# A change to a kernel

A Trainium2 kernel in Tile for eight cores. Each change is traced through the code before it is run; then its result is given, and at the end why.

## The inputs

From the reference program:

~~~python
kernel_name = 'mk_recurrent_d2_jaxref_r8_aeaab0'
~~~

The reference program's inputs, by name, type and shape, before any split over the cores:

~~~text
L0_attn_hidden_states: bfloat16 [2, 512, 256]
L0_attn_Wq: bfloat16 [256, 256]
L0_attn_Wk: bfloat16 [256, 64]
L0_attn_Wv: bfloat16 [256, 64]
L0_attn_Wo: bfloat16 [256, 256]
L0_ffn_w_gate_up: bfloat16 [2048, 256]
L0_ffn_w_down: bfloat16 [256, 1024]
L1_attn_W_in: bfloat16 [768, 256]
L1_attn_b_in: bfloat16 [768]
L1_attn_W_out: bfloat16 [256, 256]
L1_attn_b_out: bfloat16 [256]
L1_ffn_router_w: bfloat16 [256, 8]
L1_ffn_gate_w: bfloat16 [8, 256, 512]
L1_ffn_up_w: bfloat16 [8, 256, 512]
L1_ffn_down_w: bfloat16 [8, 512, 256]
~~~

## The kernel

This version passes the check below.

~~~python
import numpy as np
import ml_dtypes
from concourse import mybir
import concourse.bass as bass
BF = mybir.dt.bfloat16
F32 = mybir.dt.float32
F16 = mybir.dt.float16
U32 = mybir.dt.uint32
ALU = mybir.AluOpType
AX = mybir.AxisListType
ACTF = mybir.ActivationFunctionType
ENG = mybir.EngineType
THETA = 10000.0
def input_shard_spec():
    return {"L0_attn_hidden_states": ("core_a", None, None)}
def _tables():
    f0 = 1.0 / THETA ** (np.arange(0, 8, 2, dtype=np.float32) / 8.0)
    pos = np.arange(512, dtype=np.float32)
    ang = pos[:, None] * np.repeat(f0, 2)[None, :]
    sg8 = np.where(np.arange(8) % 2 == 0, -1.0, 1.0)[None, :]
    cs0 = np.concatenate([np.cos(ang), np.ones((512, 8)), np.sin(ang) * sg8], axis=1).astype(np.float32)
    f1 = 1.0 / THETA ** (np.arange(0, 128, 2, dtype=np.float32) / 128.0)
    a1 = pos[:, None] * np.repeat(f1, 2)[None, :]
    c1, s1 = np.cos(a1), np.sin(a1) * np.where(np.arange(128) % 2 == 0, -1.0, 1.0)[None, :]
    own = np.zeros((8, 128, 4 * 128 + 8), np.float32)
    for r in range(8):
        t = slice((r % 4) * 128, (r % 4) * 128 + 128)
        own[r, :, 0:128] = c1[t].T
        own[r, :, 128:256] = s1[t].T
        own[r, :, 256:384] = c1[t]
        own[r, :, 384:512] = s1[t]
        own[r, :, 512 + (r // 4) * 4: 516 + (r // 4) * 4] = 1.0
    cst = np.zeros((128, 128 + 8), np.float32)
    cst[:, 0:128] = np.eye(128)
    cst[:, 128:136] = np.arange(8)[None, :]
    bf = ml_dtypes.bfloat16
    return cs0, own.reshape(8 * 128, 520).astype(bf), cst.astype(bf)
def kernel(tc, ins, outs):
    nc = tc.nc
    V, A, G, T, S = nc.vector, nc.scalar, nc.gpsimd, nc.tensor, nc.sync
    cs0_np, own_np, cst_np = _tables()
    cs0_d = nc.inline_tensor(cs0_np, name="cs0_tab")
    own_d = nc.inline_tensor(own_np, name="own_tab")
    cst_d = nc.inline_tensor(cst_np, name="cst_tab")
    x = ins["L0_attn_hidden_states"][:, :, :].rearrange("b s d -> (b s) d")
    out = outs[0]
    with tc.sbuf_pool(name="c", bufs=1) as cp, tc.sbuf_pool(name="w", bufs=2) as wp, \
            tc.psum_pool(name="ps", bufs=1) as pp, \
            tc.manual_schedule(engines={ENG.PE, ENG.Activation, ENG.DVE, ENG.Pool, ENG.SP}):
        bank = {"S": 4, "T": 3, "mo": 1}
        def ps(tag, shape, dt=F32):
            return pp.tile(shape, dt, name=tag, tag=tag, bufs=bank[tag])
        pidp = T.partition_id()
        dum = cp.tile([128, 8], F32, name="dum")
        V.memset(dum[:], 0.0)
        A.activation(dum[:, 0:4], dum[:, 4:8], ACTF.Exp)
        xb = cp.tile([128, 4, 256], BF, name="xb")
        S.dma_start(out=xb[:], in_=x.rearrange("(a p) d -> p a d", p=128))
        xT = cp.tile([128, 2, 512], BF, name="xT")
        S.dma_start_transpose(out=xT[:], in_=x)
        wkv = cp.tile([128, 2, 160], BF, name="wkv")
        wq = cp.tile([128, 2, 384], BF, name="wq")
        A.dma_start(out=wkv[:, :, 0:64], in_=ins["L0_attn_Wk"].rearrange("(k p) c -> p k c", p=128))
        A.dma_start(out=wkv[:, :, 96:160], in_=ins["L0_attn_Wv"].rearrange("(k p) c -> p k c", p=128))
        A.dma_start(out=wq[:, :, 0:256], in_=ins["L0_attn_Wq"].rearrange("(k p) c -> p k c", p=128))
        cst = cp.tile([128, 136], BF, name="cst")
        S.dma_start(out=cst[:], in_=cst_d[:, :])
        rpk = cp.tile([128, 4, 24], F32, name="rpk")
        S.dma_start(out=rpk[:], in_=cs0_d[:, :].rearrange("(a p) c -> p a c", p=128))
        wguT = cp.tile([128, 2, 2048], BF, name="wguT")
        wgu = ins["L0_ffn_w_gate_up"]
        for c in range(2):
            for g in (0, 1024):
                S.dma_start_transpose(out=wguT[:, :, g + c * 512:g + c * 512 + 512], in_=wgu[g + c * 512:g + c * 512 + 512, :])
        wdT = cp.tile([128, 8, 256], BF, name="wdT")
        S.dma_start_transpose(out=wdT[:], in_=ins["L0_ffn_w_down"][:, :])
        winT = cp.tile([128, 2, 768], BF, name="winT")
        S.dma_start_transpose(out=winT[:], in_=ins["L1_attn_W_in"][:, :])
        woT = cp.tile([128, 2, 256], BF, name="woT")
        S.dma_start_transpose(out=woT[:], in_=ins["L1_attn_W_out"][:, :])
        wo = cp.tile([128, 2, 256], BF, name="wo")
        S.dma_start(out=wo[:], in_=ins["L0_attn_Wo"].rearrange("(k p) c -> p k c", p=128))
        bpad = cp.tile([1, 1024 + 128], BF, name="bpad")
        S.dma_start(out=bpad[0:1, 0:768], in_=ins["L1_attn_b_in"].rearrange("(o n) -> o n", o=1))
        S.dma_start(out=bpad[0:1, 768:1024], in_=ins["L1_attn_b_out"].rearrange("(o n) -> o n", o=1))
        rw = cp.tile([128, 2, 8], BF, name="rw")
        S.dma_start(out=rw[:], in_=ins["L1_ffn_router_w"].rearrange("(k p) e -> p k e", p=128))
        pids = S.partition_id()
        own = cp.tile([128, 520], BF, name="own")
        S.dma_start(out=own[:], in_=own_d[bass.ds(pids * 128, 128), :])
        gw = [cp.tile([128, 2, 512], BF, name=f"gw{e}") for e in range(8)]
        uw = [cp.tile([128, 2, 512], BF, name=f"uw{e}") for e in range(8)]
        dw = [cp.tile([128, 4, 256], BF, name=f"dw{e}") for e in range(8)]
        for e in range(8):
            S.dma_start(out=gw[e][:], in_=ins["L1_ffn_gate_w"][e].rearrange("(k p) i -> p k i", p=128))
            S.dma_start(out=uw[e][:], in_=ins["L1_ffn_up_w"][e].rearrange("(k p) i -> p k i", p=128))
            S.dma_start(out=dw[e][:], in_=ins["L1_ffn_down_w"][e].rearrange("(k p) i -> p k i", p=128))
        idb = cst[:, 0:128]
        meanw = cp.tile([128, 128], BF, name="meanw")
        V.memset(meanw[:], 1.0 / 256)
        zz = cp.tile([128, 512], BF, name="zz")
        V.memset(zz[:], 1.0)
        onesb = cp.tile([1, 128], BF, name="onesb")
        V.memset(onesb[:], 1.0)
        mhalf = cp.tile([128, 4], F32, name="mhalf")
        V.memset(mhalf[:], -0.5)
        kx = cp.tile([128, 16, 64], BF, name="kx")
        V.memset(kx[:], 0.0)
        V.memset(kx[:, :, 48:49], 1.0)
        negm = cp.tile([128, 8, 128], BF, name="negm")
        V.memset(negm[:], 0.0)
        qx = cp.tile([128, 2, 4, 2, 64], BF, name="qx")
        G.memset(qx[:], 0.0)
        ve = cp.tile([128, 4, 4, 33], BF, name="ve")
        G.memset(ve[:], 1.0)
        pidv = V.partition_id()
        own_v = pidv % 4
        def warm(n, tag):
            wt = ps(tag, [128, 512])
            for _ in range(n):
                T.matmul(wt[:], lhsT=meanw[:], rhs=zz[:], start=True, stop=True)
        warm(6, "S")
        for w, lo, n in ((wkv, 64, 4), (wq, 256, 16)):
            for o in range(2):
                G.tensor_copy(w[:, :, lo + o:lo + n * 8:2].rearrange("p k (h d) -> p k h d", d=4),
                              w[:, :, 0:n * 16].rearrange("p k (h d) -> p k h d", d=16)[:, :, :, 1 - o:8:2])
        ssq = cp.tile([128, 4], F32, name="ssq")
        for i in range(4):
            sqd = wp.tile([128, 256], BF, name=f"sqd{i % 2}")
            if i % 2:
                A.activation(sqd[:], xb[:, i, :], ACTF.Square, scale=1.0 / 16, accum_out=ssq[:, i:i + 1])
            else:
                V.scalar_tensor_tensor(out=sqd[:], in0=xb[:, i, :], scalar=1.0 / 256, in1=xb[:, i, :], op0=ALU.mult, op1=ALU.mult, accum_out=ssq[:, i:i + 1])
        xo = cp.tile([128, 256], BF, name="xo")
        V.tensor_copy(xo[:].unsqueeze(1), xb[:, bass.ds(own_v, 1), :])
        mps = ps("mo", [128, 4])
        for i in range(4):
            for k in range(2):
                T.matmul(mps[:, i:i + 1], lhsT=xT[:, k, i * 128:(i + 1) * 128], rhs=meanw[:, 0:1], start=k == 0, stop=k == 1)
        csk = ps("S", [128, 160])
        for k in range(2):
            T.matmul(csk[:], lhsT=meanw[:], rhs=wkv[:, k, :], start=k == 0, stop=k == 1)
        kvp = [ps("T", [128, 2, 160]) for _ in range(2)]
        for i in range(4):
            for k in range(2):
                T.matmul(kvp[i // 2][:, i % 2, :], lhsT=xT[:, k, i * 128:(i + 1) * 128], rhs=wkv[:, k, :], start=k == 0, stop=k == 1)
        csq = ps("S", [128, 384])
        for k in range(2):
            T.matmul(csq[:], lhsT=meanw[:], rhs=wq[:, k, :], start=k == 0, stop=k == 1)
        qps = ps("S", [128, 384])
        for k in range(2):
            T.matmul(qps[:], lhsT=xT[:, k, bass.ds((pidp % 4) * 128, 128)], rhs=wq[:, k, :], start=k == 0, stop=k == 1)
        warm(8, "S")
        cs = cp.tile([128, 160], F32, name="cs")
        A.activation(cs[:], csk[:], ACTF.Copy, scale=256.0)
        cq = cp.tile([128, 384], F32, name="cq")
        A.activation(cq[:], csq[:], ACTF.Copy, scale=256.0)
        sc = cp.tile([128, 4, 2], F32, name="sc")
        rs, nmr = sc[:, :, 0], sc[:, :, 1]
        nm = cp.tile([128, 4], F32, name="nm")
        V.tensor_scalar(out=nm[:], in0=mps[:], scalar1=-1.0, scalar2=None, op0=ALU.mult)
        m2 = cp.tile([128, 4], F32, name="m2")
        V.scalar_tensor_tensor(out=m2[:], in0=nm[:], scalar=-1.0, in1=nm[:], op0=ALU.mult, op1=ALU.mult)
        var = cp.tile([128, 4], F32, name="var")
        V.scalar_tensor_tensor(out=var[:], in0=ssq[:], scalar=1e-5, in1=m2[:], op0=ALU.add, op1=ALU.add)
        G.tensor_tensor(out=rs, in0=var[:], in1=mhalf[:], op=ALU.pow)
        nmo = cp.tile([128, 1], F32, name="nmo")
        V.tensor_copy(nmo[:], nm[:, bass.ds(own_v, 1)])
        kvu = cp.tile([128, 4, 96], F32, name="kvu")
        def fold(i):
            V.scalar_tensor_tensor(out=kvu[:, i, :], in0=cs[:, 0:96], scalar=nm[:, i:i + 1], in1=kvp[i // 2][:, i % 2, 0:96], op0=ALU.mult, op1=ALU.add)
        fold(0)
        fold(1)
        fold(2)
        V.tensor_tensor(out=nmr, in0=nm[:], in1=rs, op=ALU.mult)
        fold(3)
        own2 = cp.tile([128, 2], F32, name="own2")
        V.tensor_copy(own2[:].unsqueeze(1), sc[:, bass.ds(own_v, 1), :])
        rk = cp.tile([128, 4, 24], F32, name="rk")
        V.tensor_tensor(out=rk[:], in0=rpk[:], in1=rs.unsqueeze(2).broadcast_to([128, 4, 24]), op=ALU.mult)
        xn = cp.tile([128, 256], F32, name="xn")
        xh = cp.tile([128, 2, 256], BF, name="xh")
        G.tensor_scalar(out=xn[:], in0=xo[:], scalar1=own2[:, 0:1], scalar2=own2[:, 1:2], op0=ALU.mult, op1=ALU.add)
        A.activation(xh[:, 0, :], xo[:], ACTF.Identity, scale=own2[:, 0:1], bias=own2[:, 1:2])
        G.tensor_tensor(out=xh[:, 1, :], in0=xn[:], in1=xh[:, 0, :], op=ALU.subtract)
        xhT = cp.tile([128, 4, 128], BF, name="xhT")
        xhp = ps("mo", [128, 4, 128], BF)
        for u in range(2):
            for k in range(2):
                T.transpose(xhp[:, u * 2 + k, :], xh[:, u, k * 128:(k + 1) * 128], idb)
        vr = cp.tile([128, 4, 64], F32, name="vr")
        for i in range(4):
            A.activation(vr[:, i, :], kvp[i // 2][:, i % 2, 96:160], ACTF.Copy, scale=sc[:, i, 0:1])
        kn = cp.tile([128, 4, 4, 16], F32, name="kn")
        ks = cp.tile([128, 4, 4, 8], F32, name="ks")
        qn = cp.tile([128, 16, 16], F32, name="qn")
        qs = cp.tile([128, 16, 8], F32, name="qs")
        qu = cp.tile([128, 384], F32, name="qu")
        rq = cp.tile([128, 24], F32, name="rq")
        knf = kn[:].rearrange("p t v d -> p (t v) d")
        qxf = qx[:].rearrange("p a j u c -> p (a j) (u c)")
        qv = [qn[:, vp * 8:vp * 8 + 8, :].rearrange("p (u j) d -> p j u d", u=2) for vp in range(2)]
        V.tensor_tensor(out=kn[:], in0=kvu[:, :, 0:64].rearrange("p t (v d) -> p t v d", d=16), in1=rk[:, :, 0:16].unsqueeze(2).broadcast_to([128, 4, 4, 16]), op=ALU.mult)
        V.tensor_tensor(out=ks[:], in0=kvu[:, :, 64:96].rearrange("p t (v d) -> p t v d", d=8), in1=rk[:, :, 16:24].unsqueeze(2).broadcast_to([128, 4, 4, 8]), op=ALU.mult)
        V.tensor_scalar(out=rq[:].unsqueeze(1), in0=rk[:, bass.ds(own_v, 1), :], scalar1=0.25, scalar2=None, op0=ALU.mult)
        V.tensor_tensor(out=kn[:, :, :, 0:8], in0=kn[:, :, :, 0:8], in1=ks[:], op=ALU.add)
        V.scalar_tensor_tensor(out=qu[:], in0=cq[:], scalar=nmo[:], in1=qps[:], op0=ALU.mult, op1=ALU.add)
        A.copy(kx[:, :, 0:16], knf)
        A.copy(xhT[:], xhp[:])
        G.tensor_copy(kx[:, :, 16:32], kx[:, :, 0:16])
        V.tensor_tensor(out=qn[:], in0=qu[:, 0:256].rearrange("p (h d) -> p h d", d=16), in1=rq[:, 0:16].unsqueeze(1).broadcast_to([128, 16, 16]), op=ALU.mult)
        V.tensor_tensor(out=qs[:], in0=qu[:, 256:384].rearrange("p (h d) -> p h d", d=8), in1=rq[:, 16:24].unsqueeze(1).broadcast_to([128, 16, 8]), op=ALU.mult)
        V.tensor_tensor(out=kx[:, :, 32:48], in0=knf, in1=kx[:, :, 0:16], op=ALU.subtract)
        for vp in range(2):
            hs = slice(vp * 8, vp * 8 + 8)
            V.tensor_tensor(out=qn[:, hs, 0:8], in0=qn[:, hs, 0:8], in1=qs[:, hs, :], op=ALU.add)
        V.tensor_copy(qx[:, 0, :, :, 0:16], qv[0])
        A.copy(qx[:, 0, :, :, 32:48], qv[0])
        A.copy(qx[:, 1, :, :, 0:16], qv[1])
        A.copy(qx[:, 1, :, :, 32:48], qv[1])
        for vp in range(2):
            V.tensor_tensor(out=qx[:, vp, :, :, 16:32], in0=qv[vp], in1=qx[:, vp, :, :, 0:16], op=ALU.subtract)
        vn = cp.tile([128, 4, 64], F32, name="vn")
        G.tensor_tensor(out=vn[:], in0=cs[:, 96:160].unsqueeze(1).broadcast_to([128, 4, 64]), in1=nmr.unsqueeze(2).broadcast_to([128, 4, 64]), op=ALU.mult)
        G.tensor_tensor(out=vn[:], in0=vn[:], in1=vr[:], op=ALU.add)
        vv = vn[:].rearrange("p t (v d) -> p t v d", v=4)
        G.tensor_copy(ve[:, :, :, 0:16], vv)
        G.tensor_tensor(out=ve[:, :, :, 16:32], in0=vv, in1=ve[:, :, :, 0:16], op=ALU.subtract)
        h0 = cp.tile([128, 2, 8, 128], BF, name="h0")
        fg, fth = {}, {}
        def ffn(c, part=None):
            if part != 1:
                fg[c] = ps("T", [128, 4, 128])
            for s in range(4):
                if part is not None and s // 2 != part:
                    continue
                o = (s // 2) * 1024 + (c * 2 + s % 2) * 128
                for u in range(4):
                    T.matmul(fg[c][:, s, :], lhsT=wguT[:, u % 2, o:o + 128], rhs=xhT[:, u, :], start=u == 0, stop=u == 3)
        def ffn_act(c):
            th = wp.tile([128, 2, 128], F32, name="th", bufs=4)
            A.activation(th[:], fg[c][:, 0:2, :], ACTF.Tanh, scale=0.5)
            gs = wp.tile([128, 2, 128], F32, name="gs", bufs=4)
            A.copy(gs[:], fg[c][:, 0:2, :])
            fth[c] = th, gs
        def ffn_mul(c):
            th, gs = fth[c]
            V.scalar_tensor_tensor(out=th[:], in0=th[:], scalar=1.0, in1=fg[c][:, 2:4, :], op0=ALU.add, op1=ALU.mult)
            hf = wp.tile([128, 2, 128], F32, name="hf")
            G.tensor_tensor(out=hf[:], in0=th[:], in1=gs[:], op=ALU.mult)
            cc = slice(c * 2, c * 2 + 2)
            G.tensor_copy(h0[:, 0, cc, :], hf[:])
            G.tensor_tensor(out=h0[:, 1, cc, :], in0=hf[:], in1=h0[:, 0, cc, :], op=ALU.subtract)
        kT = cp.tile([128, 2, 512], BF, name="kT")
        kxf = kx[:].rearrange("p (t v) c -> p t (v c)", v=4)
        qT = cp.tile([128, 8, 128], BF, name="qT")
        q2 = cp.tile([128, 8, 128], BF, name="q2")
        atT = cp.tile([128, 2, 2, 128], BF, name="atT")
        rc = cp.tile([128, 16], F32, name="rc")
        af = cp.tile([128, 16, 16], F32, name="af")
        ah = cp.tile([128, 2, 2, 128], BF, name="ah")
        sS, opsT, pT = {}, {}, {}
        mo = [None]
        def strip(u):
            return slice(64 * u, 64 * u + 64)
        def kTr(vp, cp_):
            ktp = ps("S", [128, 512], BF)
            for t in range(4):
                T.transpose(ktp[:, t * 128:(t + 1) * 128], kxf[:, t, vp * 128:(vp + 1) * 128], idb)
            cp_(kT[:, vp, :], ktp[:])
        def qTr(vp):
            qtp = ps("S", [128, 4, 128], BF)
            for j in range(4):
                T.transpose(qtp[:, j, :], qxf[:, vp * 4 + j, :], idb)
            V.tensor_copy(qT[:, vp * 4:vp * 4 + 4, :], qtp[:])
        def Smm(w):
            if w > 7:
                return
            for u in range(2):
                sS[w, u] = ps("S", [128, 512])
                T.matmul(sS[w, u][:], lhsT=qT[strip(u), w, :], rhs=kT[strip(u), w // 4, :], start=True, stop=True, tile_position=(64 * u, 0))
        def mx(w, u):
            if w > 7:
                return
            V.tensor_reduce(out=negm[:, w, 64 * u + 48:64 * u + 49], in_=sS[w, u][:], axis=AX.X, op=ALU.max, negate=True)
        def aug(w):
            if w > 7:
                return
            if mo[0] is None:
                mo[0] = ps("mo", [128, 512])
            mp = mo[0][:, 384:512]
            T.matmul(mp, lhsT=idb, rhs=qT[:, w, :], start=True, stop=False)
            T.matmul(mp, lhsT=negm[:, w, :], rhs=idb, start=False, stop=True)
            A.copy(q2[:, w, :], mp)
        sT = {}
        def st(w):
            if w > 7:
                return
            sT[w] = [ps("T", [128, 4, 128]) for _ in range(2)]
            for t in range(4):
                for u in range(2):
                    T.matmul(sT[w][u][:, t, :], lhsT=kT[strip(u), w // 4, t * 128:(t + 1) * 128], rhs=q2[strip(u), w, :], start=True, stop=True, tile_position=(64 * u, 0))
        def ex(w, u):
            pT[w, u] = wp.tile([128, 4, 128], F16, name="pT", tag="pT", bufs=6)
            A.activation(pT[w, u][:], sT[w][u][:], ACTF.Exp)
        def pv(w):
            if w < 0:
                return
            vp, j = w // 4, w % 4
            if j == 0:
                opsT[vp] = mo[0][:, 0:264].rearrange("p (h c) -> p h c", c=33)
            for u in range(2):
                for t in range(4):
                    T.matmul(opsT[vp][:, u * 4 + j, :], lhsT=pT[w, u][:, t, :], rhs=ve[:, t, vp * 2 + u, :], start=t == 0, stop=t == 3)
        def norm(vp):
            o = opsT[vp]
            hs = slice(vp * 8, vp * 8 + 8)
            V.reciprocal(rc[:, hs], o[:, :, 32])
            V.tensor_reduce(out=af[:, hs, :], in_=o[:, :, 0:32].rearrange("p h (s d) -> p h d s", s=2), axis=AX.X, op=ALU.add)
            E = V if vp else G
            E.tensor_tensor(out=af[:, hs, :], in0=af[:, hs, :], in1=rc[:, hs].unsqueeze(2).broadcast_to([128, 8, 16]), op=ALU.mult)
            avf = af[:, hs, :].rearrange("p h d -> p (h d)")
            E.tensor_copy(ah[:, vp, 0, :], avf)
            E.tensor_tensor(out=ah[:, vp, 1, :], in0=avf, in1=ah[:, vp, 0, :], op=ALU.subtract)
        def normT(vp):
            tp = ps("S", [128, 2, 128], BF)
            for u in range(2):
                T.transpose(tp[:, u, :], ah[:, vp, u, :], idb)
            (V.tensor_copy if vp else A.copy)(atT[:, vp], tp[:])
        f0 = [None]
        def down(c):
            if c == 0:
                f0[0] = ps("S", [128, 256])
            for b in (c * 2, c * 2 + 1):
                for u in range(2):
                    T.matmul(f0[0][:], lhsT=h0[:, u, b, :], rhs=wdT[:, b, :], start=u + b == 0, stop=u == 1 and b == 7)
        ffn(0)
        kTr(0, A.copy)
        ffn_act(0)
        ffn(1)
        qTr(0)
        ffn(2, 0)
        Smm(0)
        ffn(2, 1)
        ffn_act(1)
        ffn_act(2)
        ffn_mul(0)
        mx(0, 0)
        Smm(1)
        ffn(3, 0)
        mx(0, 1)
        aug(0)
        ffn_mul(1)
        ffn_mul(2)
        ffn(3, 1)
        mx(1, 0)
        mx(1, 1)
        st(0)
        kTr(1, V.tensor_copy)
        qTr(1)
        Smm(2)
        ffn_act(3)
        ffn_mul(3)
        for w in range(8):
            mx(w + 2, 0)
            mx(w + 2, 1)
            ex(w, 0)
            pv(w - 1)
            aug(w + 1)
            Smm(w + 3)
            st(w + 1)
            ex(w, 1)
            if w == 4:
                norm(0)
            if w == 5:
                down(0)
            if w == 6:
                normT(0)
                down(1)
                down(2)
        down(3)
        pv(7)
        A.activation(dum[:, 0:4], dum[:, 4:8], ACTF.Silu)
        norm(1)
        s0 = ps("S", [128, 256])
        for u in range(2):
            T.matmul(s0[:], lhsT=atT[:, 0, u, :], rhs=wo[:, 0, :], start=u == 0, stop=False)
        g0 = cp.tile([128, 256], F32, name="g0")
        A.activation(g0[:], f0[0][:], ACTF.Silu, scale=0.5)
        normT(1)
        for u in range(2):
            T.matmul(s0[:], lhsT=atT[:, 1, u, :], rhs=wo[:, 1, :], start=False, stop=u == 1)
        x1 = cp.tile([128, 256], F32, name="x1")
        V.tensor_tensor(out=x1[:], in0=s0[:], in1=g0[:], op=ALU.mult)
        V.tensor_tensor(out=x1[:], in0=x1[:], in1=xo[:], op=ALU.add)
        st1 = cp.tile([128, 6], F32, name="st1")
        mv1 = cp.tile([128, 2], F32, name="mv1")
        rs1 = cp.tile([128, 1], F32, name="rs1")
        V.bn_stats(out=st1[:], in_=x1[:])
        V.bn_aggr(out=mv1[:], in_=st1[:])
        V.tensor_scalar(out=rs1[:], in0=mv1[:, 1:2], scalar1=1e-5, scalar2=None, op0=ALU.add)
        G.tensor_tensor(out=rs1[:], in0=rs1[:], in1=mhalf[:, 0:1], op=ALU.pow)
        xn1 = cp.tile([128, 256], BF, name="xn1")
        V.tensor_scalar(out=xn1[:], in0=x1[:], scalar1=mv1[:, 0:1], scalar2=rs1[:], op0=ALU.subtract, op1=ALU.mult)
        t1 = ps("S", [128, 2, 128], BF)
        for k in range(2):
            T.transpose(t1[:, k, :], xn1[:, k * 128:(k + 1) * 128], idb)
        x1T = cp.tile([128, 2, 128], BF, name="x1T")
        A.copy(x1T[:], t1[:])
        xnf = cp.tile([128, 256], F32, name="xnf")
        V.tensor_scalar(out=xnf[:], in0=x1[:], scalar1=mv1[:, 0:1], scalar2=rs1[:], op0=ALU.subtract, op1=ALU.mult)
        xl1 = cp.tile([128, 256], BF, name="xl1")
        V.tensor_tensor(out=xl1[:], in0=xnf[:], in1=xn1[:], op=ALU.subtract)
        l1T = cp.tile([128, 2, 128], BF, name="l1T")
        acc = cp.tile([128, 256], F32, name="acc")
        mk = cp.tile([128, 8], F32, name="mk")
        gps, ups, hhs = {}, {}, {}
        def GU(e):
            gps[e], ups[e] = ps("S", [128, 4, 128]), ps("T", [128, 4, 128])
            for p, w in ((gps[e], gw[e]), (ups[e], uw[e])):
                for b in range(4):
                    for k in range(2):
                        T.matmul(p[:, b, :], lhsT=w[:, k, b * 128:(b + 1) * 128], rhs=x1T[:, k, :], start=k == 0, stop=k == 1)
            sg = wp.tile([128, 4, 128], BF, name="sg1")
            A.activation(sg[:], gps[e][:], ACTF.Silu)
            hhs[e] = wp.tile([128, 4, 128], BF, name="hh")
            V.tensor_tensor(out=hhs[e][:], in0=ups[e][:], in1=sg[:], op=ALU.mult)
        dop = {}
        def D(e):
            dop[e] = ps("S", [128, 256])
            for b in range(4):
                T.matmul(dop[e][:], lhsT=hhs[e][:, b, :], rhs=dw[e][:, b, :], start=b == 0, stop=b == 3)
        def ACC(e):
            if e == 0:
                V.tensor_scalar(out=acc[:], in0=dop[e][:], scalar1=mk[:, 0:1], scalar2=None, op0=ALU.mult)
            else:
                V.scalar_tensor_tensor(out=acc[:], in0=dop[e][:], scalar=mk[:, e:e + 1], in1=acc[:], op0=ALU.mult, op1=ALU.add)
        GU(0)
        t2 = ps("T", [128, 2, 128], BF)
        for k in range(2):
            T.transpose(t2[:, k, :], xl1[:, k * 128:(k + 1) * 128], idb)
        V.tensor_copy(l1T[:], t2[:])
        kv = ps("mo", [128, 512])
        for k in range(2):
            T.matmul(kv[:], lhsT=x1T[:, k, :], rhs=winT[:, k, 256:768], start=k == 0, stop=False)
        T.matmul(kv[:], lhsT=onesb[:], rhs=bpad[0:1, 256:768], start=False, stop=True)
        lg = ps("T", [128, 8])
        for u, z in enumerate((x1T, l1T)):
            for k in range(2):
                T.matmul(lg[:], lhsT=z[:, k, :], rhs=rw[:, k, :], start=u + k == 0, stop=u + k == 2)
        lgs = cp.tile([128, 8], F32, name="lgs")
        V.tensor_copy(lgs[:], lg[:])
        mxv = cp.tile([128, 8], F32, name="mxv")
        V.max(out=mxv[:], in_=lgs[:])
        mi = cp.tile([128, 8], U32, name="mi")
        V.max_index(out=mi[:], in_max=mxv[:], in_values=lgs[:])
        mif = cp.tile([128, 1], F32, name="mif")
        V.tensor_copy(mif[:], mi[:, 0:1])
        pr = cp.tile([128, 1], F32, name="pr")
        A.activation(pr[:], mxv[:, 0:1], ACTF.Tanh, scale=0.5)
        ksq = cp.tile([128, 256], BF, name="ksq")
        ss = cp.tile([128, 1], F32, name="ss")
        A.activation(ksq[:], kv[:, 0:256], ACTF.Square, accum_out=ss[:])
        vt = cp.tile([128, 256], BF, name="vt")
        A.copy(vt[:], kv[:, 256:512])
        wb = cp.tile([128, 1], BF, name="wb")
        G.tensor_scalar(out=ss[:], in0=ss[:], scalar1=1e-24, scalar2=None, op0=ALU.max)
        G.tensor_tensor(out=wb[:], in0=ss[:], in1=mhalf[:, 0:1], op=ALU.pow)
        GU(1)
        V.tensor_scalar(out=pr[:], in0=pr[:], scalar1=0.5, scalar2=0.5, op0=ALU.mult, op1=ALU.add)
        V.tensor_scalar(out=mk[:], in0=cst[:, 128:136], scalar1=mif[:], scalar2=pr[:], op0=ALU.is_equal, op1=ALU.mult)
        D(0)
        vs = cp.tile([128, 128], BF, name="vs")
        vc = cp.tile([128, 128], BF, name="vc")
        G.tensor_tensor(out=vs[:], in0=vt[:, 0:128], in1=own[:, 384:512], op=ALU.mult)
        G.tensor_tensor(out=vc[:], in0=vt[:, 0:128], in1=own[:, 256:384], op=ALU.mult)
        p1 = cp.tile([128, 256], BF, name="p1")
        p2 = cp.tile([128, 128], BF, name="p2")
        ACC(0)
        V.tensor_tensor(out=p1[:, 128:256], in0=kv[:, 128:256], in1=vt[:, 128:256], op=ALU.mult)
        V.tensor_tensor(out=p2[:, 0:128:2], in0=kv[:, 1:128:2], in1=vs[:, 0:128:2], op=ALU.mult)
        V.tensor_tensor(out=p2[:, 1:128:2], in0=kv[:, 0:128:2], in1=vs[:, 1:128:2], op=ALU.mult)
        V.tensor_tensor(out=p1[:, 0:128], in0=kv[:, 0:128], in1=vc[:], op=ALU.mult)
        GU(2)
        aps = ps("mo", [128, 2])
        T.matmul(aps[:, 0:1], lhsT=p1[:, 0:128], rhs=wb[:], start=True, stop=False)
        T.matmul(aps[:, 0:1], lhsT=p2[:], rhs=wb[:], start=False, stop=True)
        T.matmul(aps[:, 1:2], lhsT=p1[:, 128:256], rhs=wb[:], start=True, stop=True)
        D(1)
        am = cp.tile([128, 2], F32, name="am")
        V.tensor_copy(am[:], aps[:])
        ACC(1)
        aall = cp.tile([128, 8, 2], F32, name="aall")
        with tc.collective(replica_groups=[list(range(8))], shared_outs=[aall[:]], sems=1) as cc:
            (recv,) = cc.sems
            inc = cc.remote_dma_broadcast_einops(aall[:], am[:], remote_sem=recv, repeat="R p f -> S p R f")
            cc.wait_inc(recv, inc, acquire=[aall[:]])
        wqs = cp.tile([128, 2, 128], BF, name="wqs")
        G.tensor_copy(wqs[:, :, 0:128:2], winT[:, :, 1:128:2])
        G.tensor_copy(wqs[:, :, 1:128:2], winT[:, :, 0:128:2])
        G.tensor_copy(bpad[0:1, 1024:1152:2], bpad[0:1, 1:128:2])
        G.tensor_copy(bpad[0:1, 1025:1152:2], bpad[0:1, 0:128:2])
        GU(3)
        D(2)
        ACC(2)
        GU(4)
        D(3)
        ACC(3)
        qq = ps("T", [128, 3, 128])
        for i, (w, b) in enumerate(((lambda k: winT[:, k, 0:128], bpad[0:1, 0:128]), (lambda k: winT[:, k, 128:256], bpad[0:1, 128:256]), (lambda k: wqs[:, k, :], bpad[0:1, 1024:1152]))):
            for k in range(2):
                T.matmul(qq[:, i, :], lhsT=w(k), rhs=x1T[:, k, :], start=k == 0, stop=False)
            T.matmul(qq[:, i, :], lhsT=b, rhs=onesb[:], start=False, stop=True)
        qr = cp.tile([128, 2, 128], BF, name="qr")
        qt = cp.tile([128, 2, 128], BF, name="qt")
        V.tensor_tensor(out=qt[:, 0, :], in0=qq[:, 0, :], in1=own[:, 0:128], op=ALU.mult)
        V.tensor_tensor(out=qt[:, 1, :], in0=qq[:, 2, :], in1=own[:, 128:256], op=ALU.mult)
        A.copy(qr[:, 1, :], qq[:, 1, :])
        V.tensor_tensor(out=qr[:, 0, :], in0=qt[:, 0, :], in1=qt[:, 1, :], op=ALU.add)
        GU(5)
        D(4)
        ACC(4)
        GU(6)
        D(5)
        ACC(5)
        asum = cp.tile([128, 2], F32, name="asum")
        atmp = cp.tile([128, 8, 2], F32, name="atmp")
        V.tensor_tensor(out=atmp[:], in0=aall[:], in1=own[:, 512:520].unsqueeze(2).broadcast_to([128, 8, 2]), op=ALU.mult)
        V.tensor_reduce(out=asum[:], in_=atmp[:].rearrange("p r f -> p f r"), axis=AX.X, op=ALU.add)
        qa = cp.tile([128, 2, 128], BF, name="qa")
        for k in range(2):
            V.tensor_scalar(out=qa[:, k, :], in0=qr[:, k, :], scalar1=asum[:, k:k + 1], scalar2=None, op0=ALU.mult)
        GU(7)
        D(6)
        ACC(6)
        yp = ps("mo", [128, 256])
        T.matmul(yp[:], lhsT=idb, rhs=xn1[:], start=True, stop=False)
        T.matmul(yp[:], lhsT=onesb[:], rhs=bpad[0:1, 768:1024], start=False, stop=False)
        for k in range(2):
            T.matmul(yp[:], lhsT=qa[:, k, :], rhs=woT[:, k, :], start=False, stop=k == 1)
        D(7)
        ACC(7)
        g1 = cp.tile([128, 256], F32, name="g1")
        A.activation(g1[:], acc[:], ACTF.Silu)
        fin = cp.tile([128, 256], F32, name="fin")
        V.tensor_tensor(out=fin[:], in0=yp[:], in1=g1[:], op=ALU.mult)
        res = cp.tile([128, 256], BF, name="res")
        V.tensor_tensor(out=res[:], in0=fin[:], in1=x1[:], op=ALU.add)
        every = cp.tile([128, 8, 256], BF, name="every")
        with tc.collective(replica_groups=[list(range(8))], shared_outs=[every[:]], sems=1) as cc:
            (recv,) = cc.sems
            inc = cc.remote_dma_broadcast_einops(every[:], res[:], remote_sem=recv, repeat="R p f -> S p R f")
            cc.wait_inc(recv, inc, acquire=[every[:]])
        S.dma_start(out=out.rearrange("b s d -> (b s) d").rearrange("(r p) f -> p r f", p=128), in_=every[:])
~~~

## The check

Each version is built for the chip and then run in the instruction-level simulator with its race detector on. The run must end, and the outputs must be finite and agree with the reference within bounds. A version can fail by a data race, a semaphore race, a deadlock, NaN or inf, wrong values, a read of memory that it has not written, or a refusal by the build. The simulator fills memory that was never written with NaN and refuses most reads of bytes that still belong to an earlier tile. Tile gives a tile its slot at its first write; tiles of one tag take their slots in the order in which the code first writes them, while other ready work may be reordered; a deadlock over slots is found when the kernel is built.

## Change 1, to the kernel above

~~~diff
--- before.py
+++ after.py
@@ -336,39 +336,41 @@
                     T.matmul(f0[0][:], lhsT=h0[:, u, b, :], rhs=wdT[:, b, :], start=u + b == 0, stop=u == 1 and b == 7)
         ffn(0)
         kTr(0, A.copy)
+        qTr(0)
         ffn_act(0)
-        ffn(1)
-        qTr(0)
-        ffn(2, 0)
+        ffn_mul(0)
+        ffn(1, 0)
         Smm(0)
-        ffn(2, 1)
+        ffn(1, 1)
         ffn_act(1)
-        ffn_act(2)
-        ffn_mul(0)
         mx(0, 0)
         Smm(1)
-        ffn(3, 0)
+        ffn(2, 0)
         mx(0, 1)
         aug(0)
+        ffn(2, 1)
         ffn_mul(1)
-        ffn_mul(2)
-        ffn(3, 1)
+        st(0)
+        ffn_act(2)
         mx(1, 0)
         mx(1, 1)
-        st(0)
+        ffn_mul(2)
         kTr(1, V.tensor_copy)
         qTr(1)
         Smm(2)
-        ffn_act(3)
-        ffn_mul(3)
+        ffn(3)
+        aug(1)
         for w in range(8):
             mx(w + 2, 0)
+            if w == 0:
+                ffn_act(3)
+                ffn_mul(3)
             mx(w + 2, 1)
             ex(w, 0)
             pv(w - 1)
-            aug(w + 1)
             Smm(w + 3)
             st(w + 1)
+            aug(w + 2)
             ex(w, 1)
             if w == 4:
                 norm(0)
~~~

### Trace

1. The diff, in order.
- `qTr(0)` moves ahead of `ffn_act(0)` (tag S, `qT`).
- `ffn_mul(0)` follows `ffn_act(0)` directly (`fg[0]`, tag T).
- `ffn(1)` splits into parts 0 and 1 around `Smm(0)`; `ffn(2, ...)` moves later; `ffn(3, 0)`/`ffn(3, 1)` become one `ffn(3)` after `Smm(2)`.
- `st(0)` moves ahead of `ffn_act(2)`, `mx(1, ...)` and `ffn_mul(2)`; with `ffn(3)` now after `Smm(2)`, the two T tiles of `st(0)` are first written before `fg[3]`.
- `aug(1)` is added before the loop; in the loop `aug(w + 1)` goes and `aug(w + 2)` comes after `st(w + 1)`, ahead of `ex(w, 1)` (bank `mo`, `q2`).
- `ffn_act(3)`/`ffn_mul(3)` move into trip w = 0, between the two `mx(2, ...)`.

2. Does the part split write every column of `fg[1]`? `part != 1` creates the tile, so `ffn(1, 0)` allocates and writes s = 0, 1 and `ffn(1, 1)` writes s = 2, 3. `ffn_act(1)` reads `0:2` and `ffn_mul(1)` reads `2:4`, both afterwards. `Smm(0)` between the parts writes S banks, and each s-group runs u = 0..3 unbroken. For c = 2, `aug(0)` between the parts writes `mo`. Columns and groups are intact.

3. Per-engine order before the loop, under `manual_schedule`.
- PE: ffn0, kTr0, qTr0, ffn(1,0), Smm0, ffn(1,1), Smm1, ffn(2,0), aug0, ffn(2,1), st0, kTr1, qTr1, Smm2, ffn3, aug1.
- ACT: kT0 copy, act0, act1, aug0 copy, act2, aug1 copy.
- DVE: qT0 copy, mul0, mx(0,0), mx(0,1), mul1, mx(1,0), mx(1,1), mul2, kT1 copy, qT1 copy.

4. Tag S, four slots. kTr0 and qTr0 take two and Smm0 two. Smm1 needs the first two back: their copies sit early on ACT and DVE. kTr1 and qTr1 need `sS[0, *]`, released by mx(0,*); DVE reaches these after mul0, whose inputs are ffn0 and act0. Smm2 needs `sS[1, *]`, released by mx(1,*), after mul1, whose inputs are ffn(1,1) and act1. All producers stand earlier on PE. No cycle here.

5. Tag T, three slots; `kvp` held two, call them 0 and 1. fg0 takes 2, fg1 and fg2 take the `kvp` slots after the folds and the `vr` reads. `st(0)` needs two: fg0 is released by act0 and mul0, fg1 by act1 and mul1. mul1 follows mx(0,1) on DVE, which needs only Smm0. So sT(0) enters. fg3 needs the slot of fg2, released by act2 and mul2; act2 follows the aug0 copy on ACT, whose matmuls precede ffn(2,1) on PE. mul2 follows mx(1,1). All of it is reachable, so ffn3 runs.

6. Could trip w = 0 lock over T? ACT now runs: act3, ex(0,0), aug2 copy, ex(0,1). The aug2 copy waits for PE, which must first finish `st(1)`. Therefore `st(1)` must find two slots without ex(0,1). T holds sT(0,0), sT(0,1) and fg3. fg3 is released by act3 and by the first DVE instruction of mul3, the only later reader; `hf` on Pool reads SBUF. act3 waits on ffn3, which precedes aug1 on PE, and mul3 follows mx(2,0), which needs Smm2. sT(0,0) is released by ex(0,0), which follows act3. Two slots are thus released without ex(0,1).

7. Which two would the allocator give? Under a fixed rotation, sT(1,1) would want the slot of sT(0,1), which ex(0,1) releases, and that would close a cycle. Slots here come from a free pool when a tile is first written, with waits where none is free. When sT(1,1) is first written, the freed slots of fg3 and sT(0,0) satisfy the pair in either order. No printed line binds a tile to a rotating index, so the cycle does not form from this code.

8. A middle trip, w = 3. On entry sT(3,0) and sT(3,1) are live, and the third slot was released by ex(2,1) in the trip before. ex(3,0) gives the second, so `st(4)` enters ahead of the aug5 copy and ex(3,1). `st(4)` reads `q2[:, 4]`, copied by aug4 in trip 2. `aug(5)` reads `negm[:, 5]`, written by mx(5,0) and mx(5,1) at the top of trip 3, and `qT[:, 5]` from qTr1.

9. First and last trips of the aug chain. aug0 and aug1 precede the loop, after mx(0,*) and mx(1,*). Trips 0..5 do aug 2..7; in trips 6 and 7 the guard `w > 7` returns. `st(1)` at w = 0 reads `q2[:, 1]` from aug1; `st(7)` at w = 6 reads the aug7 result of trip 5. Every `q2` head is written once, before its reader.

10. Does the `start=True` of aug destroy a sum of `pv` in bank `mo`? The Trainium skill's PSUM page says that such a matmul clears written bits over the bank, not data, and that MATMULs complete in program order. Each `pv` group runs t = 0..3 without an aug inside; finished data in columns 0..263 stays while aug uses 384..511. `norm(0)` at w = 4 reads after pv(3) and aug6; pv(4), which reuses those columns, is written in trip 5 and waits on that read. The `mo` tile begins at aug0, after the `xhp` copy to `xhT` released its predecessor.

11. Could ACT reading `mp` collide with PE or DVE in that bank? The next PE writer is pv(w) and Tile serialises two engines in one bank of a tile, the hazard the PSUM page warns of. Ordered by tracked dependences.

12. Remaining buffers. S in the loop: mx(w+2,*) releases Smm(w+2) before Smm(w+3); the last Smm is at w = 4, before `f0` at w = 5. `pT` has six buffers, and two heads of two tiles need four. `th` and `gs` have four buffers for four chunks. `h0` chunk 3 is ready from trip 0, long before `down(3)`. No new operand form or allocation appears.

13. Forecast. The riskiest new access is the pair of T tiles of `st(1)` with the aug2 copy ahead of ex(0,1) on ACT; `ffn_mul(3)` placed earlier in trip 0 plus ex(0,0) release the two slots. What doubt remains is slot choice in that one trip, which would show as a build-time deadlock. The version is expected to pass.

Verdict before the run: it passes the check (chance of passing: 77 in 100).

### Result

The version passed the check.

## Why change 1 passed

A near version deadlocked:

~~~text
concourse.bass_interp.DeadlockException: Deadlock detected!
Tile T_510 (needed by I-512, InstMatmult from kernel.py::302) is waiting for a slot of tag 'T' (without tag= or offset=, a tile's tag is its name) of pool 'ps' (bufs=3); all of that tag's slots are held by T_445, T_481, T_509.
If the tiles on a line above must be live at the same time, raise bufs= for their tag or give some of them another tag.
Core 0, ins I-513, InstMatmult from kernel.py::302 deadlocked waiting for instruction I-512, InstMatmult from kernel.py::302 to start in instruction I-513
[cut]
~~~

From that version to this one:

~~~diff
--- before.py
+++ after.py
@@ -359,10 +359,11 @@
         qTr(1)
         Smm(2)
-        ffn(3, 0)
+        ffn(3)
         aug(1)
         for w in range(8):
             mx(w + 2, 0)
             if w == 0:
-                ffn(3, 1)
+                ffn_act(3)
+                ffn_mul(3)
             mx(w + 2, 1)
             ex(w, 0)
@@ -372,7 +373,4 @@
             aug(w + 2)
             ex(w, 1)
-            if w == 0:
-                ffn_act(3)
-                ffn_mul(3)
             if w == 4:
                 norm(0)
~~~

The tightest place is trip `w == 0`. When `st(1)` starts, tag T's three slots hold `sT(0,0)`, `sT(0,1)` and `fg[3]`, and `st(1)` writes two new T tiles. On PE `aug(2)` follows `st(1)`. On ACT the copy of `aug(2)` precedes `ex(0, 1)`, so `ex(0, 1)` cannot supply either slot.

The code puts `ffn_act(3)` and `ffn_mul(3)` ahead of `ex(w, 0)`. Their reads are the last ones of `fg[3]`, and they need only `ffn(3)`, which PE issues before `aug(1)`, the copy of `aug(1)` ahead on ACT, and `mx(2, 0)` ahead on DVE. `fg[3]` and then `sT(0,0)`, through `ex(0, 0)`, free two slots.

The near version ran `ffn_act(3)` after `ex(w, 1)`. Only `ex(0, 0)` then frees a slot before the `aug(2)` copy. `sT(1,0)` takes it, and `sT(1,1)` waits for `sT(0,1)` or `fg[3]`, both released behind that copy on ACT. The message shows T_510 waiting with T_445, T_481 and T_509 holding all three. Line 302 is the matmul of `st`, and a count of tiles and instructions in one sequence back from I-512 makes T_510 `sT(1,1)` and the holders, in the order printed, `sT(0,1)`, `fg[3]` and `sT(1,0)`.

The deciding rule is in the code and message: a slot must not be awaited by an instruction that its releasing instruction waits on, unless enough other slots of the tag are released without that instruction.

On a chip. No chip run of this version is shown, and a pass in the simulator leaves that open.

The trace in hindsight. The forecast was right, and step 6 decided it: it names the two releases, `fg[3]` and `sT(0,0)`, that come without `ex(0,1)`. The near version removes exactly one of them and deadlocks. Step 7 leaned on the builder's free pool. A recount of a strict rotation does give `sT(1,1)` the slot of `sT(0,1)`, which would close the cycle, so the pass settles that doubt and step 13's doubt over slot choice. Recounted without a fault: steps 8 and 9 (`st(4)` with `q2[:, 4]` from trip 2; `aug` 2 to 7 in trips 0 to 5) and step 12 (last `Smm` at w = 4).

To carry over. When a matmul that needs fresh PSUM slots moves ahead of another whose ACT copy precedes a tile's release, count the slots freed by instructions that stand before that copy, and compare with the number of new tiles.
